# A change to a kernel

A Trainium2 kernel in raw Bass. Each change is traced through the code before it is run; then its result is given, and at the end why.

## The inputs

From the reference program:

~~~python
kernel_name = 'mk_seq_preln_d1_jaxref_r8_e99c20'
~~~

The reference program's inputs, by name, type and shape:

~~~text
L0_attn_hidden_size: float32 [2, 1024, 512]
L0_attn_Wq_c: float32 [192, 512]
L0_attn_bq_c: float32 [192]
L0_attn_Wq_up: float32 [6144, 192]
L0_attn_bq_up: float32 [6144]
L0_attn_Wkv_c: float32 [128, 512]
L0_attn_bkv_c: float32 [128]
L0_attn_Wkv_up: float32 [8192, 64]
L0_attn_bkv_up: float32 [8192]
L0_attn_Wo: float32 [512, 128]
L0_attn_bo: float32 [512]
L0_ffn_k0: bool [512, 512]
L0_ffn_s0: float32 []
L0_ffn_k1: bool [512, 512]
L0_ffn_s1: float32 []
L0_ffn_k2: bool [512, 512]
L0_ffn_s2: float32 []
~~~

## The kernel

This version passes the check below. Parts that the changes do not touch are left out, as marked.

~~~python
from contextlib import ExitStack
import numpy as np
import concourse.bass as bass
from concourse import mybir
F32 = mybir.dt.float32
F32R = mybir.dt.float32r
U8 = mybir.dt.uint8
ACT = mybir.ActivationFunctionType
ALU = mybir.AluOpType
AX = mybir.AxisListType
ds = bass.ds
P = 128
NH = 32
NOPE, ROPE, VH = 128, 64, 128
QHEAD = NOPE + ROPE
QL, KVL = 192, 64
QB = QL - P
HID = 512
KT = HID // P
BATCH, SEQ = 2, 1024
TOK = BATCH * SEQ
TT = TOK // P
BLK = 512
NB = TOK // BLK
UN = BLK // P
KEYT = SEQ // P
NG = NB * NH
EPS = 1e-5
SCALE = float(1.0 / np.sqrt(QHEAD))
EXC = round(HID * 0.8)
INH = float(np.float32(-0.8 / (1.0 - 0.8)))
R_WK, R_BK, R_BQ, R_QR, R_N = 256, 320, 321, 322, 450
HG = 4
def f32(ap):
    return ap.bitcast(F32)
def prepare(nc, dram, keep):
    with ExitStack() as ctx:
        sb = lambda n, s, d=F32: ctx.enter_context(nc.sbuf_tensor(n, s, d))
        ps = lambda n: ctx.enter_context(nc.psum_tensor(n, [P, 512], F32))
        sem = lambda n: ctx.enter_context(nc.semaphore(n))
        raw = [sb(f"raw{i}", [P, HG, R_N]) for i in range(2)]
        full = sb("w_full", [P, HG, 2, P])
        high = sb("w_high", [P, HG, 2, P], F32R)
        split = [sb(f"w_split{i}", [P, HG, 3, P], F32R) for i in range(2)]
        wcA, wcB, bqk = sb("wcA", [P, NH]), sb("wcB", [P, NH]), sb("bqk", [P, NH])
        bqr = sb("bqr", [P, NH])
        x_all = sb("x_all", [P, TT, HID])
        xn, xnT = sb("xn", [P, UN, HID]), sb("xnT", [P, KT, BLK])
        wqc, wkvc = sb("wqc", [P, KT, 2 * P]), sb("wkvc", [P, KT, P])
        pb = sb("proj_bias", [P, 3])
        st, mv = sb("st", [P, UN, 6]), sb("mv", [P, UN, 2])
        std, rstd = sb("std", [P, UN]), sb("rstd", [P, UN])
        eps, ones, spare = sb("eps", [P, 1]), sb("ones", [P, P]), sb("spare_p", [P, 1])
        kvf, qaf, qbf = sb("kvf", [P, BLK]), sb("qaf", [P, TOK]), sb("qbf", [P, TOK])
        psA, psB, psC = ps("psA"), ps("psB"), ps("psC")
        psT = [ps("psT0"), ps("psT1")]
        psN = ps("psN")
        psE, psF = ps("psE"), ps("psF")
        raw_in = [sem(f"raw_in{i}") for i in range(2)]
        split_out = [sem(f"split_out{i}") for i in range(2)]
        bias_in, w_in, x_in, absorbed, emptied, full_done, split_done, const = (
            sem(n) for n in ("bias_in", "w_in", "x_in", "absorbed", "emptied", "full_done", "split_done", "const"))
        stats, std_done, rstd_done, xn_ready, xn_used, xnT_ready = (
            sem(n) for n in ("stats_p", "std_done", "rstd_done", "xn_ready", "xn_used", "xnT_ready"))
        proj_done, proj_out, part_high, n_done, n_high, n_out, c_done = (
            sem(n) for n in ("proj_done", "proj_out", "part_high", "n_done", "n_high", "n_out", "c_done"))
        groups = NH // HG
        W = 66
        vA = psE[:, 0:HG * W].rearrange("p (h c) -> p h c", c=W)
        vB = psF[:, 0:HG * W].rearrange("p (h c) -> p h c", c=W)
        vC = psF[:, HG * W:HG * (W + 2)].rearrange("p (h c) -> p h c", c=2)
        ident = keep["ident"]
        block = ctx.enter_context(nc.Block())
        def turns(eng, head, turn):
            head(0)
            with eng.Fori(0, NB - 1) as n:
                turn(n, n + 1)
            turn(NB - 1, None)
        @block.gpsimd
        def _(pool):
            for free in (emptied, proj_out, n_out, split_done, xn_used, xnT_ready, xnT_ready, *split_out):
                pool.sem_inc(free, 1)
            nc.gpsimd.memset(ident[:], 0.0).then_inc(const, 1)
            nc.gpsimd.memset(ones[:], 1.0).then_inc(const, 1)
            nc.gpsimd.memset(eps[:], EPS).then_inc(const, 1)
            pool.wait_ge(const, 3)
            nc.gpsimd.affine_select(out=ident[:], in_=ident[:], compare_op=ALU.not_equal, fill=1.0, base=0,
                                    pattern=[[-1, P]], channel_multiplier=1).then_inc(const, 1)
        @block.sync
        def _(sp):
            def load(g, i):
                sp.dma_start(raw[i][:], dram["raw"][g].rearrange("p (h c) -> p h c", h=HG)).then_inc(raw_in[i], 16)
            def load_x(n):
                if n:
                    sp.wait_ge(x_in, 16 * n)
                sp.dma_start(x_all[:, UN * n:UN * (n + 1), :],
                             dram["x"][n * BLK:(n + 1) * BLK, :].rearrange("(t p) d -> p t d", p=P)).then_inc(x_in, 16)
            def store(g, i):
                sp.dma_start(dram["weff"][g].rearrange("h p c -> p h c"),
                             f32(split[i][:].rearrange("p h t c -> p h (t c)"))).then_inc(split_out[i], 16)
            load_x(0)
            sp.dma_start(wkvc[:], dram["wkvcT"].rearrange("(k p) c -> p k c", p=P)).then_inc(w_in, 16)
            sp.dma_start(wqc[:], dram["wqcT"].rearrange("(k p) c -> p k c", p=P)).then_inc(w_in, 16)
            sp.dma_start(pb[:], dram["pb"]).then_inc(w_in, 16)
            load_x(1)
            load(0, 0)
            load(1, 1)
            sp.dma_start(bqr[P - ROPE:P, :], dram["bqrT"]).then_inc(bias_in, 16)
            load_x(2)
            load_x(3)
            with sp.Fori(0, groups // 2 - 1) as g2:
                for i in range(2):
                    sp.wait_ge(split_done, 2 * g2 + i + 2)
                    store(2 * g2 + i, i)
                    load(2 * g2 + i + 2, i)
            for i in range(2):
                sp.wait_ge(split_done, groups + i)
                store(groups - 2 + i, i)
            for i in range(2):
                sp.wait_ge(split_out[i], 16 * (groups // 2) + 1)
        @block.tensor
        def _(pe):
            mm = nc.tensor.matmul
            def turned(n):
                for t in range(UN):
                    pe.wait_ge(xnT_ready, UN * n + t + 1)
                    pe.wait_ge(xn_ready, UN * n + t + 1)
                    for k in range(KT):
                        last = nc.tensor.transpose(psT[t % 2][:, k * P:(k + 1) * P], xn[:, t, k * P:(k + 1) * P], ident[:])
                    last.then_inc(xn_used, 1)
            def project(n):
                pe.wait_ge(xnT_ready, UN * n + UN + 2)
                pe.wait_ge(proj_out, 3 * n + 1)
                for out, w, c in ((psA, wkvc, 0), (psB, wqc, 0), (psC, wqc, P)):
                    for k in range(KT):
                        last = mm(out[:], w[:, k, c:c + P], xnT[:, k, :], start=(k == 0), stop=(k == KT - 1))
                    last.then_inc(proj_done, 1)
            def absorb(n, i):
                pe.wait_ge(raw_in[i], 16 * n + 16)
                pe.wait_ge(emptied, 2 * n + i + 1)
                for h in range(HG):
                    right = raw[i][:, h, R_WK:R_WK + W]
                    mm(vA[:, h, :], raw[i][:, h, 0:P], right, start=True, stop=True)
                    mm(vB[:, h, :], raw[i][:, h, P:2 * P], right, start=True, stop=True)
                    last = mm(vC[0:KVL, h, :], raw[i][:, h, R_WK:R_BK], raw[i][:, h, R_BK:R_QR],
                              start=True, stop=True)
                last.then_inc(absorbed, 1)
            def head(n):
                pe.wait_ge(const, 4)
                turned(n)
                pe.wait_ge(w_in, 48)
            def turn(n, nxt):
                project(n)
                absorb(n, 0)
                if nxt is not None:
                    turned(nxt)
                pe.wait_ge(n_out, n + 1)
                pe.wait_ge(part_high, 3 * n + 1)
                absorb(n, 1)
                for u in range(UN):
                    last = nc.tensor.transpose(psN[:, u * KVL:(u + 1) * KVL], kvf[0:KVL, u * P:(u + 1) * P],
                                               ident[0:KVL, 0:KVL])
                last.then_inc(n_done, 1)
            turns(pe, head, turn)
            pe.wait_ge(emptied, groups + 1)
            pe.wait_ge(split_done, groups + 1)
            for t in range(TT):
                tok = slice(t * P, (t + 1) * P)
                out = psA[:, t * NH:(t + 1) * NH]
                mm(out, qaf[:, tok], wcA[:], start=True, stop=False)
                mm(out, qbf[0:QB, tok], wcB[0:QB, :], start=False, stop=False)
                last = mm(out, ones[:], bqk[:], start=False, stop=True)
            last.then_inc(c_done, 1)
        @block.scalar
        def _(act):
            def deviation(n):
                act.wait_ge(stats, 2 * UN * n + 2 * UN)
                nc.scalar.activation(std[:], mv[:, :, 1], ACT.Sqrt, bias=eps[:]).then_inc(std_done, 1)
            def read_turned(n):
                for t in range(UN):
                    act.wait_ge(xn_used, UN * n + t + 2)
                    nc.scalar.activation(xnT[:, :, t * P:(t + 1) * P], psT[t % 2][:].rearrange("p (k c) -> p k c", k=KT),
                                         ACT.Copy).then_inc(xnT_ready, 1)
            def read_absorbed(n, i):
                g = 2 * n + i
                act.wait_ge(absorbed, g + 1)
                act.wait_ge(split_done, g + 1)
                heads = ds(g * HG, HG)
                nc.scalar.activation(full[:, :, 0, 0:KVL], vA[:, :, 0:KVL], ACT.Copy, scale=SCALE)
                nc.scalar.activation(full[:, :, 1, 0:KVL], vB[:, :, 0:KVL], ACT.Copy, scale=SCALE)
                nc.scalar.activation(wcA[:, heads], vA[:, :, KVL], ACT.Copy, scale=SCALE)
                nc.scalar.activation(wcB[:, heads], vB[:, :, KVL], ACT.Copy, scale=SCALE)
                nc.scalar.activation(keep["beff"][0:KVL, heads], vC[0:KVL, :, 1], ACT.Copy,
                                     scale=SCALE).then_inc(emptied, 1)
            def head(n):
                act.wait_ge(const, 3)
                deviation(n)
                read_turned(n)
                act.wait_ge(w_in, 48)
            def turn(n, nxt):
                if nxt is not None:
                    deviation(nxt)
                tok = ds(n * BLK, BLK)
                act.wait_ge(n_out, n + 1)
                for j, (out, src) in enumerate(((kvf[:], psA), (qaf[:, tok], psB), (qbf[:, tok], psC))):
                    act.wait_ge(proj_done, 3 * n + j + 1)
                    nc.scalar.activation(out, src[:], ACT.Identity,
                                         bias=pb[:, j:j + 1]).then_inc(proj_out, 1)
                read_absorbed(n, 0)
                if nxt is not None:
                    read_turned(nxt)
                read_absorbed(n, 1)
            turns(act, head, turn)
        @block.vector
        def _(dve):
            v = nc.vector
            def norm(n):
                rows = lambda t: x_all[:, ds(UN * n + t, 1), :].rearrange("p o d -> p (o d)")
                dve.wait_ge(x_in, 16 * n + 16)
                v.memset(spare[:], 0.0)
                for t in range(UN):
                    v.bn_stats(st[:, t, :], rows(t)).then_inc(stats, 1)
                dve.wait_ge(stats, 2 * UN * n + UN)
                v.memset(spare[:], 0.0)
                for t in range(UN):
                    v.bn_aggr(mv[:, t, :], st[:, t, :]).then_inc(stats, 1)
                dve.wait_ge(std_done, n + 1)
                v.reciprocal(rstd[:], std[:]).then_inc(rstd_done, 1)
                dve.wait_ge(rstd_done, n + 1)
                dve.wait_ge(xn_used, UN * n + 1)
                for t in range(UN):
                    v.tensor_scalar(xn[:, t, :], rows(t), mv[:, t, 0:1], rstd[:, t:t + 1],
                                    ALU.subtract, ALU.mult).then_inc(xn_ready, 1)
            def split_latents(n):
                tok = ds(n * BLK, BLK)
                for j, (src, rows, hi, lo) in enumerate(((kvf[:], P, "kvTH", "kvTL"), (qaf[:, tok], P, "qaH", "qaL"),
                                                         (qbf[:, tok], QB, "qbH", "qbL"))):
                    dve.wait_ge(proj_out, 3 * n + j + 2)
                    v.tensor_copy(keep[hi][:, tok], src).then_inc(part_high, 1)
                    dve.wait_ge(part_high, 3 * n + j + 1)
                    v.tensor_tensor(keep[lo][0:rows, tok], src[0:rows], f32(keep[hi][0:rows, tok]), ALU.subtract)
            def split_absorbed(n, i):
                g = 2 * n + i
                dve.wait_ge(split_done, g + 1)
                heads = ds(g * HG, HG)
                dve.wait_ge(raw_in[i], 16 * n + 16)
                v.scalar_tensor_tensor(out=bqk[:, heads], in0=raw[i][:, :, R_BK], scalar=SCALE,
                                       in1=raw[i][:, :, R_BQ], op0=ALU.mult, op1=ALU.mult)
                v.tensor_scalar(full[:, :, :, KVL:P], raw[i][:, :, R_QR:R_N].rearrange("p h (s c) -> p h s c", s=2),
                                SCALE, None, ALU.mult).then_inc(full_done, 1)
                dve.wait_ge(emptied, g + 2)
                dve.wait_ge(full_done, 4 * g + 1)
                v.tensor_copy(high[:], full[:]).then_inc(full_done, 1)
                dve.wait_ge(split_out[i], 16 * n + 1)
                v.tensor_copy(split[i][:, :, 0, :], full[:, :, 0, :]).then_inc(full_done, 1)
                v.tensor_copy(split[i][0:QB, :, 2, :], full[0:QB, :, 1, :]).then_inc(full_done, 1)
                dve.wait_ge(full_done, 4 * g + 4)
                v.tensor_tensor(split[i][:, :, 1, :], full[:, :, 0, :], f32(high[:, :, 0, :]), ALU.subtract)
                v.tensor_tensor(split[i][QB:P, :, 2, :], full[QB:P, :, 1, :], f32(high[QB:P, :, 1, :]),
                                ALU.subtract).then_inc(split_done, 1)
            def turn(n, nxt):
                if nxt is not None:
                    norm(nxt)
                split_latents(n)
                split_absorbed(n, 0)
                split_absorbed(n, 1)
                dve.wait_ge(n_done, n + 1)
                four = psN[:, 0:UN * KVL].rearrange("p (u c) -> p u c", u=UN)
                kvn = keep["kvn"][:, ds(UN * n, UN), :]
                v.tensor_copy(kvn[:, :, 0:KVL], four).then_inc(n_high, 1)
                dve.wait_ge(n_high, n + 1)
                v.tensor_tensor(kvn[:, :, KVL:P], four, f32(kvn[:, :, 0:KVL]), ALU.subtract).then_inc(n_out, 1)
            turns(dve, norm, turn)
            dve.wait_ge(bias_in, 16)
            v.tensor_scalar(keep["beff"][KVL:P, :], bqr[KVL:P, :], SCALE, None, ALU.mult)
            dve.wait_ge(c_done, 1)
            v.tensor_copy(keep["c_all"][:].rearrange("p (n h u) -> p n u h", n=NB, h=NH),
                          psA[:].rearrange("p (n u h) -> p n u h", n=NB, h=NH))
def event(g, k):
    if isinstance(g, int):
        if g == -1:
            return 1
        if g == NG or (g == NG - 1 and k > 6):
            return 9 * g + k - 3
    return 9 * g + k - 2
def bank(g, k, par):
    return event(g, k) % 2 if isinstance(g, int) else (par + k) % 2
def attention(nc, dram, keep):
    with ExitStack() as ctx:
        sb = lambda n, s, d=F32: ctx.enter_context(nc.sbuf_tensor(n, s, d))
        sem = lambda n: ctx.enter_context(nc.semaphore(n))
# ... lines 292 to 298 left out
        PTH = [sb(f"PTH{i}", [P, KEYT, BLK], F32R) for i in range(2)]
        PTL = [sb(f"PTL{i}", [P, KEYT, BLK], F32R) for i in range(2)]
# ... lines 301 to 303 left out
        bv, ones = sb("bv", [NH, VH]), sb("ones_row", [NH, BLK])
        unit = sb("unit_tile", [P, VH])
        S = ctx.enter_context(nc.psum_tensor("S", [P, 2, SEQ], F32))
        X = ctx.enter_context(nc.psum_tensor("X", [P, 2, BLK], F32))
        O = ctx.enter_context(nc.psum_tensor("O", [P, BLK], F32))
        V = ctx.enter_context(nc.psum_tensor("V", [P, BLK], F32))
# ... lines 310 to 318 left out
        ident = keep["ident"]
        block = ctx.enter_context(nc.Block())
        def steps(eng, body, after=2):
# ... lines 322 to 331 left out
        def exists(g):
            return not isinstance(g, int) or 0 <= g < NG
        def turns(g, par):
            return g // 2 + 1 if isinstance(g, int) else (g - par) // 2 + 1
        @block.sync
        def _(sp):
            def load(g, weights, par):
                if not isinstance(g, int) or g >= 2:
                    sp.wait_ge(x_filled, event(g - 3, 6))
                sp.dma_start(f32(weff[par][:].rearrange("p t c -> p (t c)")), weights).then_inc(weff_in[par], 16)
            load(0, dram["weff_h"][0], 0)
            load(1, dram["weff_h"][1], 1)
            two_on = dram["weff_h"][2:NH]
            sp.dma_start(bv[:], dram["bv"]).then_inc(bv_in, 16)
            sp.dma_start(keep["x0"][:], dram["x"][0:BLK, :].rearrange("(t p) d -> p t d", p=P)).then_inc(ffn_in, 16)
            sp.dma_start(keep["wo"][:], dram["woT"]).then_inc(ffn_in, 16)
            sp.dma_start(keep["bo"][:], dram["bo"].partition_broadcast(P)).then_inc(ffn_in, 16)
            for j in range(3):
                sp.dma_start(keep["flags"][:, j], dram[f"k{j}"].rearrange("(k p) n -> p k n", p=P)).then_inc(ffn_in, 16)
                sp.dma_start(keep["sc"][:, j:j + 1], dram[f"s{j}"].partition_broadcast(P)).then_inc(ffn_in, 16)
            def body(g, b, h, par):
                if exists(g - 1):
                    last = 1 - par
                    sp.wait_ge(recip_ready, g)
                    with nc.allow_non_contiguous_dma(reason="512 numbers, turned from columns into a row"):
                        sp.dma_start(dram["row"][last].rearrange("(u p) -> p u", p=P),
                                     recip[:, last * UN:(last + 1) * UN]).then_inc(recip_out, 16)
                    sp.wait_ge(recip_out, 16 * g)
                    sp.dma_start(recip_row[last][:], dram["row"][last].partition_broadcast(P)).then_inc(row_in[last], 16)
                if exists(g + 2):
                    load(g + 2, two_on[h] if not isinstance(g, int) else dram["weff_h"][(h + 2) % NH], par)
            steps(sp, body, after=1)
# ... lines 364 to 382 left out
                    nc.gpsimd.tensor_scalar(keep["w0"][:], keep["flags"][:, 0], 2.0, -1.0, ALU.mult, ALU.add)
                if b == 3:
                    for t in range(UN):
                        nc.gpsimd.tensor_tensor(keep["x0"][:, t, :], keep["x0"][:, t, :], keep["bo"][:], ALU.add)
# ... lines 387 to 570 left out
            def low_q(g, h, par):
                dve.wait_ge(high_out, event(g, 6))
                v.scalar_tensor_tensor(out=qeL[1 - par][:], in0=X[:, bank(g, 6, par), :], scalar=keep["beff"][:, ds(h, 1)],
                                       in1=f32(qeH[1 - par][:]), op0=ALU.add, op1=ALU.subtract).then_inc(low_out, 1)
# ... lines 575 to 621 left out
def feed_forward(nc, dram, keep):
    with ExitStack() as ctx:
        sb = lambda n, s, d=F32: ctx.enter_context(nc.sbuf_tensor(n, s, d))
        ps = lambda n: ctx.enter_context(nc.psum_tensor(n, [P, 512], F32))
        sem = lambda n: ctx.enter_context(nc.semaphore(n))
        x0, flags, wo, bo, sc, row2, eps = (keep[n] for n in ("x0", "flags", "wo", "bo", "sc", "row2", "eps4"))
        w = [keep["w0"], sb("ffn_w1", [P, KT, HID], F32R), sb("ffn_w2", [P, KT, HID], F32R)]
        sc2, spare = sb("sc2", [P, 3]), sb("spare", [P, 1])
# ... lines 630 to 636 left out
        L = [ps(f"L{i}") for i in range(4)]
        C = [ps(f"C{i}") for i in range(4)]
        x_in = [sem(f"x1_in{n}") for n in range(NB)]
# ... lines 640 to 644 left out
        ident = keep["ident"]
        block = ctx.enter_context(nc.Block())
        def turns(eng, head, tail):
            head(0)
            with eng.Fori(0, NB - 1) as n:
                tail(n, n + 1)
            tail(NB - 1, None)
        @block.sync
        def _(sp):
            for n in range(1, NB):
                sp.dma_start(x1[:, UN * n:UN * (n + 1), :],
                             dram["x"][n * BLK:(n + 1) * BLK, :].rearrange("(t p) d -> p t d", p=P)).then_inc(x_in[n], 16)
            with sp.Fori(0, NB) as n:
                sp.wait_ge(y_done, UN * n + UN + 1)
                sp.dma_start(dram["out"][ds(n * BLK, BLK), :].rearrange("(t p) d -> p t d", p=P), y[:]).then_inc(stored, 16)
            sp.wait_ge(stored, 16 * NB + 1)
        @block.gpsimd
        def _(pool):
            for free in (stored, y_done):
                pool.sem_inc(free, 1)
            for n in range(1, NB):
                if n < 3:
                    for k in range(KT):
                        last = nc.gpsimd.tensor_scalar(w[n][:, k, :], flags[:, n, k, :], row2[:, k, 0:1], row2[:, k, 1:2],
                                                       ALU.mult, ALU.add)
                    last.then_inc(w_ready, 1)
                pool.wait_ge(x_in[n], 16)
                for t in range(UN * n, UN * (n + 1)):
                    last = nc.gpsimd.tensor_tensor(x1[:, t, :], x1[:, t, :], bo[:], ALU.add)
                last.then_inc(x_bo, 1)
        @block.tensor
        def _(pe):
            mm = nc.tensor.matmul
            def project(n):
                pe.wait_ge(vs_ready, n + 1)
                for t in range(UN):
                    mm(C[t][:], vs[:, t * P:(t + 1) * P], wo[:], start=True, stop=True).then_inc(projected, 1)
            def turn(n):
                pe.wait_ge(normed, UN * n + UN)
                for k in range(KT):
                    for t in range(UN):
                        last = nc.tensor.transpose(C[k][:, t * P:(t + 1) * P], xn2[:, t, k * P:(k + 1) * P], ident[:])
                    last.then_inc(turned, 1)
            def hidden(layer):
                for m in range(KT):
                    cols = slice(m * P, (m + 1) * P)
                    for k in range(KT):
                        mm(L[m][:], w[layer][:, k, cols], aH[layer][:, k, :], start=(k == 0), stop=False)
                        last = mm(L[m][:], w[layer][:, k, cols], aL[layer][:, k, :], start=False, stop=(k == KT - 1))
                    last.then_inc(layers_done, 1)
            def head(n):
                project(n)
                turn(n)
            def tail(n, nxt):
                pe.wait_ge(y_done, UN * n + 1)
                pe.wait_ge(split_in, KT * n + KT)
                hidden(0)
                if nxt is not None:
                    project(nxt)
                pe.wait_ge(w_ready, 1)
                pe.wait_ge(split_h, 2 * KT * n + KT)
                hidden(1)
                if nxt is not None:
                    turn(nxt)
                pe.wait_ge(w_ready, 2)
                pe.wait_ge(split_h, 2 * KT * n + 2 * KT)
                for t in range(UN):
                    tok = slice(t * P, (t + 1) * P)
                    for k in range(KT):
                        mm(L[t][:], aH[2][:, k, tok], w[2][:, k, :], start=(k == 0), stop=False)
                        last = mm(L[t][:], aL[2][:, k, tok], w[2][:, k, :], start=False, stop=(k == KT - 1))
                    last.then_inc(layers_done, 1)
            turns(pe, head, tail)
        @block.scalar
        def _(act):
            def copy_sum(n):
                nc.scalar.activation(vs[:], keep["vsum"][:, ds(n * BLK, BLK)], ACT.Copy).then_inc(vs_ready, 1)
            def deviation(n):
                act.wait_ge(stats, 2 * UN * n + 2 * UN)
                nc.scalar.activation(std[:], mv[:, :, 1], ACT.Sqrt, bias=eps[:]).then_inc(std_done, 1)
            def high(n):
                for k in range(KT):
# ... lines 727 to 737 left out
            def head(n):
                copy_sum(n)
                deviation(n)
                high(n)
                act.wait_ge(const, 1)
            def tail(n, nxt):
                if nxt is not None:
                    act.wait_ge(projected, UN * nxt)
                    copy_sum(nxt)
                relu(n, 0)
                if nxt is not None:
                    deviation(nxt)
                relu(n, 1)
                if nxt is not None:
                    high(nxt)
# ... lines 753 to 757 left out
            def norm(n):
                first = isinstance(n, int) and n == 0
                if not first:
                    dve.wait_ge(x_bo, n)
                for t in range(UN):
                    row_t = x1[:, ds(UN * n + t, 1), :].rearrange("p o d -> p (o d)")
                    dve.wait_ge(projected, UN * n + t + 1)
                    v.tensor_tensor(row_t, C[t][:], x0[:, t, :] if first else row_t, ALU.add).then_inc(summed, 1)
                dve.wait_ge(summed, UN * n + UN)
                v.memset(spare[:], 0.0)
                for t in range(UN):
                    v.bn_stats(st[:, t, :], x1[:, ds(UN * n + t, 1), :].rearrange("p o d -> p (o d)")).then_inc(stats, 1)
                dve.wait_ge(stats, 2 * UN * n + UN)
                v.memset(spare[:], 0.0)
                for t in range(UN):
                    v.bn_aggr(mv[:, t, :], st[:, t, :]).then_inc(stats, 1)
                dve.wait_ge(std_done, n + 1)
                v.reciprocal(rstd[:], std[:]).then_inc(rstd_done, 1)
                dve.wait_ge(rstd_done, n + 1)
                for t in range(UN):
                    v.tensor_scalar(xn2[:, t, :], x1[:, ds(UN * n + t, 1), :].rearrange("p o d -> p (o d)"),
                                    mv[:, t, 0:1], rstd[:, t:t + 1], ALU.subtract, ALU.mult).then_inc(normed, 1)
# ... lines 780 to 788 left out
            def head(n):
                norm(n)
                low(n)
# ... lines 792 to 805 left out
def layer(nc, dram):
    with ExitStack() as ctx:
        sb = lambda c, n, s, d=F32: c.enter_context(nc.sbuf_tensor(n, s, d))
        keep = {"ident": sb(ctx, "ident", [P, P]), "vsum": sb(ctx, "vsum", [P, TOK])}
        keep |= {
            "x0": sb(ctx, "x0", [P, UN, HID]), "wo": sb(ctx, "wo", [P, HID]), "bo": sb(ctx, "bo", [P, HID]),
            "flags": sb(ctx, "flags", [P, 3, KT, HID], U8), "sc": sb(ctx, "sc", [P, 3]),
            "w0": sb(ctx, "ffn_w0", [P, KT, HID], F32R), "row": sb(ctx, "row", [P, KT]),
# ... lines 814 to 817 left out
                "beff": sb(inner, "beff", [P, NH]), "c_all": sb(inner, "c_all", [P, NG * UN]),
                "kvTH": sb(inner, "kvTH", [P, TOK], F32R), "kvTL": sb(inner, "kvTL", [P, TOK], F32R),
                "kvn": sb(inner, "kvn", [P, TT, P], F32R),
                "qaH": sb(inner, "qaH", [P, TOK], F32R), "qaL": sb(inner, "qaL", [P, TOK], F32R),
                "qbH": sb(inner, "qbH", [P, TOK], F32R), "qbL": sb(inner, "qbL", [P, TOK], F32R),
# ... lines 823 to 826 left out
def laid_out(a):
    t = lambda n: np.asarray(a["L0_attn_" + n])
    wq = t("Wq_up").reshape(NH, QHEAD, QL)
    bq = t("bq_up").reshape(NH, QHEAD)
    wkv = t("Wkv_up").reshape(NH, NOPE + VH, KVL)
    bkv = t("bkv_up").reshape(NH, NOPE + VH)
    twice = np.r_[0:P, P:QL, P:QL]
    raw = np.concatenate([wq[:, :NOPE][:, :, twice], wkv[:, :NOPE], bkv[:, :NOPE, None], bq[:, :NOPE, None],
                          wq[:, NOPE:].transpose(0, 2, 1)[:, 0:P],
                          wq[:, NOPE:].transpose(0, 2, 1)[:, np.r_[P:QL, P:QL]]], axis=2)
    wvT = wkv[:, NOPE:].transpose(0, 2, 1)
    bqc = t("bq_c")
    out = {
        "x": t("hidden_size").reshape(TOK, HID),
        "raw": raw.reshape(NH // HG, HG, P, R_N).transpose(0, 2, 1, 3).reshape(NH // HG, P, HG * R_N),
        "bqrT": bq[:, NOPE:].T,
        "wqcT": t("Wq_c").T[:, twice], "wkvcT": t("Wkv_c").T,
        "pb": np.stack([t("bkv_c"), bqc[:P], bqc[np.r_[P:QL, P:QL]]], axis=1),
        "wv": np.concatenate([wvT, wvT], axis=1), "bv": bkv[:, NOPE:],
        "woT": t("Wo").T, "bo": t("bo"),
# ... lines 847 to 851 left out
def kernel(**inputs):
# ... lines 853 to 856 left out
    dram = {n: nc.dram_tensor("in_" + n, v.shape, mybir.dt.from_np(v.dtype), kind="ExternalInput").ap()
            for n, v in arrays.items()}
    dram["out"] = nc.dram_tensor("out", (TOK, HID), F32, kind="ExternalOutput").ap()
    dram["weff"] = nc.dram_tensor("weff_scratch", (NH // HG, HG, P, 3 * P), F32, kind="Internal").ap()
    dram["weff_h"] = dram["weff"].rearrange("g h p c -> (g h) p c")
    dram["row"] = nc.dram_tensor("row_scratch", (2, BLK), F32, kind="Internal").ap()
# ... lines 863 to 866 left out
~~~

## The check

Each version is built for the chip and then run in the instruction-level simulator with its race detector on. The run must end, and the outputs must be finite and agree with the reference within bounds. A version can fail by a data race, a semaphore race, a deadlock, NaN or inf, wrong values, a read of memory that it has not written, or a refusal by the build. The simulator fills memory that was never written with NaN and refuses most reads of bytes that still belong to an earlier tile.

## Change 1, to the kernel above

~~~diff
--- before.py
+++ after.py
@@ -29,7 +29,11 @@
 SCALE = float(1.0 / np.sqrt(QHEAD))
 EXC = round(HID * 0.8)
 INH = float(np.float32(-0.8 / (1.0 - 0.8)))
-R_WK, R_BK, R_BQ, R_QR, R_N = 256, 320, 321, 322, 450
+R_WK = QL
+R_BK = R_WK + KVL
+R_BQ = R_BK + 1
+R_QR = R_BQ + 1
+R_N = R_QR + 2 * ROPE
 HG = 4
 def f32(ap):
     return ap.bitcast(F32)
@@ -40,35 +44,39 @@
         sem = lambda n: ctx.enter_context(nc.semaphore(n))
         raw = [sb(f"raw{i}", [P, HG, R_N]) for i in range(2)]
         full = sb("w_full", [P, HG, 2, P])
-        high = sb("w_high", [P, HG, 2, P], F32R)
         split = [sb(f"w_split{i}", [P, HG, 3, P], F32R) for i in range(2)]
-        wcA, wcB, bqk = sb("wcA", [P, NH]), sb("wcB", [P, NH]), sb("bqk", [P, NH])
-        bqr = sb("bqr", [P, NH])
+        wcA, wcB, bqk, bqr = (sb(n, [P, NH]) for n in ("wcA", "wcB", "bqk", "bqr"))
+        wcAH, wcAL, wcBHL = (sb(n, [P, NH], F32R) for n in ("wcAH", "wcAL", "wcBHL"))
+        scales = sb("scales", [P, HG, 2, ROPE])
         x_all = sb("x_all", [P, TT, HID])
-        xn, xnT = sb("xn", [P, UN, HID]), sb("xnT", [P, KT, BLK])
-        wqc, wkvc = sb("wqc", [P, KT, 2 * P]), sb("wkvc", [P, KT, P])
+        xn, xnH, xnL = keep["x0"], keep["w0"], sb("xnL", [P, KT, BLK], F32R)
+        cT = xn[0:NH].rearrange("p t d -> p (t d)")
+        wl = sb("w_latent", [P, KT, 3 * P])
+        wlH, wlL = sb("w_latentH", [P, KT, 3 * P], F32R), sb("w_latentL", [P, KT, 3 * P], F32R)
         pb = sb("proj_bias", [P, 3])
         st, mv = sb("st", [P, UN, 6]), sb("mv", [P, UN, 2])
         std, rstd = sb("std", [P, UN]), sb("rstd", [P, UN])
-        eps, ones, spare = sb("eps", [P, 1]), sb("ones", [P, P]), sb("spare_p", [P, 1])
-        kvf, qaf, qbf = sb("kvf", [P, BLK]), sb("qaf", [P, TOK]), sb("qbf", [P, TOK])
+        eps, ones, spare, bsum = (sb(n, [P, 1]) for n in ("eps", "ones", "spare_p", "bqk_sum"))
+        kvf, qaf, qbf = sb("kvf", [P, BLK]), sb("qaf", [P, BLK]), sb("qbf", [P, BLK])
         psA, psB, psC = ps("psA"), ps("psB"), ps("psC")
         psT = [ps("psT0"), ps("psT1")]
         psN = ps("psN")
         psE, psF = ps("psE"), ps("psF")
         raw_in = [sem(f"raw_in{i}") for i in range(2)]
         split_out = [sem(f"split_out{i}") for i in range(2)]
-        bias_in, w_in, x_in, absorbed, emptied, full_done, split_done, const = (
-            sem(n) for n in ("bias_in", "w_in", "x_in", "absorbed", "emptied", "full_done", "split_done", "const"))
-        stats, std_done, rstd_done, xn_ready, xn_used, xnT_ready = (
-            sem(n) for n in ("stats_p", "std_done", "rstd_done", "xn_ready", "xn_used", "xnT_ready"))
-        proj_done, proj_out, part_high, n_done, n_high, n_out, c_done = (
-            sem(n) for n in ("proj_done", "proj_out", "part_high", "n_done", "n_high", "n_out", "c_done"))
+        bias_in, w_in, x_in, absorbed, emptied, rope_done, half_done, split_done, const = (
+            sem(n) for n in ("bias_in", "w_in", "x_in", "absorbed", "emptied", "rope_done", "half_done", "split_done", "const"))
+        stats, std_done, rstd_done, xn_ready, xn_used, xnH_ready, xnL_ready, wlH_ready, wlL_ready = (
+            sem(n) for n in ("stats_p", "std_done", "rstd_done", "xn_ready", "xn_used", "xnH_ready", "xnL_ready",
+                             "wlH_ready", "wlL_ready"))
+        proj_done, proj_out, latent_low, n_done, n_high, n_out = (
+            sem(n) for n in ("proj_done", "proj_out", "latent_low", "n_done", "n_high", "n_out"))
+        wc_high, wc_ready, bsum_done, bsum_out, cT_done, cT_out, c_done = (
+            sem(n) for n in ("wc_high", "wc_ready", "bsum_done", "bsum_out", "cT_done", "cT_out", "c_done"))
         groups = NH // HG
         W = 66
         vA = psE[:, 0:HG * W].rearrange("p (h c) -> p h c", c=W)
         vB = psF[:, 0:HG * W].rearrange("p (h c) -> p h c", c=W)
-        vC = psF[:, HG * W:HG * (W + 2)].rearrange("p (h c) -> p h c", c=2)
         ident = keep["ident"]
         block = ctx.enter_context(nc.Block())
         def turns(eng, head, turn):
@@ -78,14 +86,30 @@
             turn(NB - 1, None)
         @block.gpsimd
         def _(pool):
-            for free in (emptied, proj_out, n_out, split_done, xn_used, xnT_ready, xnT_ready, *split_out):
+            for free in (emptied, proj_out, latent_low, n_out, split_done, xn_used, xnL_ready, xnL_ready, *split_out):
                 pool.sem_inc(free, 1)
             nc.gpsimd.memset(ident[:], 0.0).then_inc(const, 1)
             nc.gpsimd.memset(ones[:], 1.0).then_inc(const, 1)
             nc.gpsimd.memset(eps[:], EPS).then_inc(const, 1)
-            pool.wait_ge(const, 3)
+            nc.gpsimd.memset(scales[:], SCALE).then_inc(const, 1)
+            pool.wait_ge(const, 4)
             nc.gpsimd.affine_select(out=ident[:], in_=ident[:], compare_op=ALU.not_equal, fill=1.0, base=0,
                                     pattern=[[-1, P]], channel_multiplier=1).then_inc(const, 1)
+            pool.wait_ge(wlH_ready, 1)
+            nc.gpsimd.tensor_tensor(wlL[:], wl[:], f32(wlH[:]), ALU.subtract).then_inc(wlL_ready, 1)
+            def scale_rope(n, i):
+                pool.wait_ge(raw_in[i], 16 * n + 16)
+                pool.wait_ge(split_done, 2 * n + i + 1)
+                nc.gpsimd.tensor_tensor(full[:, :, :, KVL:P], raw[i][:, :, R_QR:R_N].rearrange("p h (s c) -> p h s c", s=2),
+                                        scales[:], ALU.mult).then_inc(rope_done, 1)
+            with pool.Fori(0, NB) as n:
+                scale_rope(n, 0)
+                tok = ds(n * BLK, BLK)
+                for j, (src, rows, part) in enumerate(((kvf, P, "kvT"), (qaf, P, "qa"), (qbf, QB, "qb"))):
+                    pool.wait_ge(proj_out, 3 * n + j + 2)
+                    nc.gpsimd.tensor_tensor(keep[part + "L"][0:rows, tok], src[0:rows, :], f32(keep[part + "H"][0:rows, tok]),
+                                            ALU.subtract).then_inc(latent_low, 1)
+                scale_rope(n, 1)
         @block.sync
         def _(sp):
             def load(g, i):
@@ -99,8 +123,7 @@
                 sp.dma_start(dram["weff"][g].rearrange("h p c -> p h c"),
                              f32(split[i][:].rearrange("p h t c -> p h (t c)"))).then_inc(split_out[i], 16)
             load_x(0)
-            sp.dma_start(wkvc[:], dram["wkvcT"].rearrange("(k p) c -> p k c", p=P)).then_inc(w_in, 16)
-            sp.dma_start(wqc[:], dram["wqcT"].rearrange("(k p) c -> p k c", p=P)).then_inc(w_in, 16)
+            sp.dma_start(wl[:], dram["wlT"].rearrange("(k p) c -> p k c", p=P)).then_inc(w_in, 16)
             sp.dma_start(pb[:], dram["pb"]).then_inc(w_in, 16)
             load_x(1)
             load(0, 0)
@@ -123,17 +146,20 @@
             mm = nc.tensor.matmul
             def turned(n):
                 for t in range(UN):
-                    pe.wait_ge(xnT_ready, UN * n + t + 1)
+                    pe.wait_ge(xnL_ready, UN * n + t + 1)
                     pe.wait_ge(xn_ready, UN * n + t + 1)
                     for k in range(KT):
                         last = nc.tensor.transpose(psT[t % 2][:, k * P:(k + 1) * P], xn[:, t, k * P:(k + 1) * P], ident[:])
                     last.then_inc(xn_used, 1)
             def project(n):
-                pe.wait_ge(xnT_ready, UN * n + UN + 2)
+                pe.wait_ge(xnL_ready, UN * n + UN + 2)
                 pe.wait_ge(proj_out, 3 * n + 1)
-                for out, w, c in ((psA, wkvc, 0), (psB, wqc, 0), (psC, wqc, P)):
+                for j, out in enumerate((psA, psB, psC)):
+                    c = slice(j * P, (j + 1) * P)
                     for k in range(KT):
-                        last = mm(out[:], w[:, k, c:c + P], xnT[:, k, :], start=(k == 0), stop=(k == KT - 1))
+                        mm(out[:], wlH[:, k, c], xnH[:, k, :], start=(k == 0), stop=False)
+                        mm(out[:], wlH[:, k, c], xnL[:, k, :], start=False, stop=False)
+                        last = mm(out[:], wlL[:, k, c], xnH[:, k, :], start=False, stop=(k == KT - 1))
                     last.then_inc(proj_done, 1)
             def absorb(n, i):
                 pe.wait_ge(raw_in[i], 16 * n + 16)
@@ -141,35 +167,40 @@
                 for h in range(HG):
                     right = raw[i][:, h, R_WK:R_WK + W]
                     mm(vA[:, h, :], raw[i][:, h, 0:P], right, start=True, stop=True)
-                    mm(vB[:, h, :], raw[i][:, h, P:2 * P], right, start=True, stop=True)
-                    last = mm(vC[0:KVL, h, :], raw[i][:, h, R_WK:R_BK], raw[i][:, h, R_BK:R_QR],
-                              start=True, stop=True)
+                    last = mm(vB[:, h, :], raw[i][:, h, P:R_BK], right, start=True, stop=True)
                 last.then_inc(absorbed, 1)
             def head(n):
-                pe.wait_ge(const, 4)
+                pe.wait_ge(const, 5)
                 turned(n)
-                pe.wait_ge(w_in, 48)
+                pe.wait_ge(wlL_ready, 1)
             def turn(n, nxt):
                 project(n)
                 absorb(n, 0)
                 if nxt is not None:
                     turned(nxt)
                 pe.wait_ge(n_out, n + 1)
-                pe.wait_ge(part_high, 3 * n + 1)
+                pe.wait_ge(proj_out, 3 * n + 2)
                 absorb(n, 1)
                 for u in range(UN):
                     last = nc.tensor.transpose(psN[:, u * KVL:(u + 1) * KVL], kvf[0:KVL, u * P:(u + 1) * P],
                                                ident[0:KVL, 0:KVL])
                 last.then_inc(n_done, 1)
             turns(pe, head, turn)
-            pe.wait_ge(emptied, groups + 1)
-            pe.wait_ge(split_done, groups + 1)
-            for t in range(TT):
-                tok = slice(t * P, (t + 1) * P)
-                out = psA[:, t * NH:(t + 1) * NH]
-                mm(out, qaf[:, tok], wcA[:], start=True, stop=False)
-                mm(out, qbf[0:QB, tok], wcB[0:QB, :], start=False, stop=False)
-                last = mm(out, ones[:], bqk[:], start=False, stop=True)
+            pe.wait_ge(wc_ready, 1)
+            mm(psA[0:NH, 0:1], bqk[:], ones[:], start=True, stop=True).then_inc(bsum_done, 1)
+            pe.wait_ge(latent_low, 3 * NB + 1)
+            banks = (psB, psC, psT[0], psT[1])
+            for n in range(NB):
+                tok, out = slice(n * BLK, (n + 1) * BLK), banks[n][0:NH, :]
+                mm(out, wcAH[:], keep["qaH"][:, tok], start=True, stop=False)
+                mm(out, wcAH[:], keep["qaL"][:, tok], start=False, stop=False)
+                mm(out, wcAL[:], keep["qaH"][:, tok], start=False, stop=False)
+                mm(out, wcBHL[:], keep["qbH"][:, tok], start=False, stop=False)
+                mm(out, wcBHL[0:QB, :], keep["qbL"][0:QB, tok], start=False, stop=True).then_inc(cT_done, 1)
+            for n in range(NB):
+                pe.wait_ge(cT_out, n + 1)
+                for t in range(UN * n, UN * (n + 1)):
+                    last = nc.tensor.transpose(psE[:, t * NH:(t + 1) * NH], cT[:, t * P:(t + 1) * P], ident[0:NH, 0:NH])
             last.then_inc(c_done, 1)
         @block.scalar
         def _(act):
@@ -179,38 +210,47 @@
             def read_turned(n):
                 for t in range(UN):
                     act.wait_ge(xn_used, UN * n + t + 2)
-                    nc.scalar.activation(xnT[:, :, t * P:(t + 1) * P], psT[t % 2][:].rearrange("p (k c) -> p k c", k=KT),
-                                         ACT.Copy).then_inc(xnT_ready, 1)
+                    nc.scalar.activation(xnH[:, :, t * P:(t + 1) * P], psT[t % 2][:].rearrange("p (k c) -> p k c", k=KT),
+                                         ACT.Copy).then_inc(xnH_ready, 1)
             def read_absorbed(n, i):
                 g = 2 * n + i
                 act.wait_ge(absorbed, g + 1)
                 act.wait_ge(split_done, g + 1)
                 heads = ds(g * HG, HG)
                 nc.scalar.activation(full[:, :, 0, 0:KVL], vA[:, :, 0:KVL], ACT.Copy, scale=SCALE)
-                nc.scalar.activation(full[:, :, 1, 0:KVL], vB[:, :, 0:KVL], ACT.Copy, scale=SCALE)
+                nc.scalar.activation(full[0:QB, :, 1, 0:KVL], vB[0:QB, :, 0:KVL], ACT.Copy, scale=SCALE)
                 nc.scalar.activation(wcA[:, heads], vA[:, :, KVL], ACT.Copy, scale=SCALE)
-                nc.scalar.activation(wcB[:, heads], vB[:, :, KVL], ACT.Copy, scale=SCALE)
-                nc.scalar.activation(keep["beff"][0:KVL, heads], vC[0:KVL, :, 1], ACT.Copy,
+                nc.scalar.activation(wcB[0:QB, heads], vB[0:QB, :, KVL], ACT.Copy, scale=SCALE)
+                nc.scalar.activation(keep["beff"][0:KVL, heads], vB[QB:P, :, KVL + 1], ACT.Copy,
                                      scale=SCALE).then_inc(emptied, 1)
             def head(n):
-                act.wait_ge(const, 3)
+                act.wait_ge(w_in, 32)
+                nc.scalar.activation(wlH[:], wl[:], ACT.Copy).then_inc(wlH_ready, 1)
+                act.wait_ge(const, 4)
                 deviation(n)
                 read_turned(n)
-                act.wait_ge(w_in, 48)
             def turn(n, nxt):
                 if nxt is not None:
                     deviation(nxt)
                 tok = ds(n * BLK, BLK)
                 act.wait_ge(n_out, n + 1)
-                for j, (out, src) in enumerate(((kvf[:], psA), (qaf[:, tok], psB), (qbf[:, tok], psC))):
+                act.wait_ge(latent_low, 3 * n + 1)
+                for j, (out, src, hi) in enumerate(((kvf, psA, "kvTH"), (qaf, psB, "qaH"), (qbf, psC, "qbH"))):
                     act.wait_ge(proj_done, 3 * n + j + 1)
-                    nc.scalar.activation(out, src[:], ACT.Identity,
-                                         bias=pb[:, j:j + 1]).then_inc(proj_out, 1)
+                    nc.scalar.activation(out[:], src[:], ACT.Identity, bias=pb[:, j:j + 1])
+                    nc.scalar.activation(keep[hi][:, tok], src[:], ACT.Identity, bias=pb[:, j:j + 1]).then_inc(proj_out, 1)
                 read_absorbed(n, 0)
                 if nxt is not None:
                     read_turned(nxt)
                 read_absorbed(n, 1)
             turns(act, head, turn)
+            act.wait_ge(bsum_done, 1)
+            nc.scalar.activation(bsum[0:NH, :], psA[0:NH, 0:1], ACT.Copy).then_inc(bsum_out, 1)
+            act.wait_ge(bsum_out, 1)
+            for n, out in enumerate((psB, psC, psT[0], psT[1])):
+                act.wait_ge(cT_done, n + 1)
+                nc.scalar.activation(cT[:, n * BLK:(n + 1) * BLK], out[0:NH, :], ACT.Identity,
+                                     bias=bsum[0:NH, :]).then_inc(cT_out, 1)
         @block.vector
         def _(dve):
             v = nc.vector
@@ -231,38 +271,38 @@
                 for t in range(UN):
                     v.tensor_scalar(xn[:, t, :], rows(t), mv[:, t, 0:1], rstd[:, t:t + 1],
                                     ALU.subtract, ALU.mult).then_inc(xn_ready, 1)
-            def split_latents(n):
-                tok = ds(n * BLK, BLK)
-                for j, (src, rows, hi, lo) in enumerate(((kvf[:], P, "kvTH", "kvTL"), (qaf[:, tok], P, "qaH", "qaL"),
-                                                         (qbf[:, tok], QB, "qbH", "qbL"))):
-                    dve.wait_ge(proj_out, 3 * n + j + 2)
-                    v.tensor_copy(keep[hi][:, tok], src).then_inc(part_high, 1)
-                    dve.wait_ge(part_high, 3 * n + j + 1)
-                    v.tensor_tensor(keep[lo][0:rows, tok], src[0:rows], f32(keep[hi][0:rows, tok]), ALU.subtract)
+            def low_turned(n):
+                for t in range(UN):
+                    dve.wait_ge(xnH_ready, UN * n + t + 1)
+                    at = (slice(None), slice(None), slice(t * P, (t + 1) * P))
+                    v.tensor_tensor(xnL[at], psT[t % 2][:].rearrange("p (k c) -> p k c", k=KT), f32(xnH[at]),
+                                    ALU.subtract).then_inc(xnL_ready, 1)
             def split_absorbed(n, i):
                 g = 2 * n + i
-                dve.wait_ge(split_done, g + 1)
                 heads = ds(g * HG, HG)
                 dve.wait_ge(raw_in[i], 16 * n + 16)
                 v.scalar_tensor_tensor(out=bqk[:, heads], in0=raw[i][:, :, R_BK], scalar=SCALE,
                                        in1=raw[i][:, :, R_BQ], op0=ALU.mult, op1=ALU.mult)
-                v.tensor_scalar(full[:, :, :, KVL:P], raw[i][:, :, R_QR:R_N].rearrange("p h (s c) -> p h s c", s=2),
-                                SCALE, None, ALU.mult).then_inc(full_done, 1)
+                dve.wait_ge(rope_done, g + 1)
                 dve.wait_ge(emptied, g + 2)
-                dve.wait_ge(full_done, 4 * g + 1)
-                v.tensor_copy(high[:], full[:]).then_inc(full_done, 1)
                 dve.wait_ge(split_out[i], 16 * n + 1)
-                v.tensor_copy(split[i][:, :, 0, :], full[:, :, 0, :]).then_inc(full_done, 1)
-                v.tensor_copy(split[i][0:QB, :, 2, :], full[0:QB, :, 1, :]).then_inc(full_done, 1)
-                dve.wait_ge(full_done, 4 * g + 4)
-                v.tensor_tensor(split[i][:, :, 1, :], full[:, :, 0, :], f32(high[:, :, 0, :]), ALU.subtract)
-                v.tensor_tensor(split[i][QB:P, :, 2, :], full[QB:P, :, 1, :], f32(high[QB:P, :, 1, :]),
+                high, low = split[i][:, :, 0, :], split[i][:, :, 1, :]
+                v.tensor_copy(high, full[:, :, 0, :]).then_inc(half_done, 1)
+                v.tensor_copy(split[i][0:QB, :, 2, :], full[0:QB, :, 1, :]).then_inc(half_done, 1)
+                dve.wait_ge(half_done, 2 * g + 1)
+                v.tensor_tensor(low, full[:, :, 0, :], f32(high), ALU.subtract)
+                dve.wait_ge(half_done, 2 * g + 2)
+                v.tensor_tensor(split[i][QB:P, :, 2, :], full[0:QB, :, 1, :], f32(split[i][0:QB, :, 2, :]),
                                 ALU.subtract).then_inc(split_done, 1)
+            def head(n):
+                norm(n)
+                low_turned(n)
             def turn(n, nxt):
                 if nxt is not None:
                     norm(nxt)
-                split_latents(n)
                 split_absorbed(n, 0)
+                if nxt is not None:
+                    low_turned(nxt)
                 split_absorbed(n, 1)
                 dve.wait_ge(n_done, n + 1)
                 four = psN[:, 0:UN * KVL].rearrange("p (u c) -> p u c", u=UN)
@@ -270,12 +310,18 @@
                 v.tensor_copy(kvn[:, :, 0:KVL], four).then_inc(n_high, 1)
                 dve.wait_ge(n_high, n + 1)
                 v.tensor_tensor(kvn[:, :, KVL:P], four, f32(kvn[:, :, 0:KVL]), ALU.subtract).then_inc(n_out, 1)
-            turns(dve, norm, turn)
+            turns(dve, head, turn)
+            dve.wait_ge(emptied, groups + 1)
+            v.tensor_copy(wcAH[:], wcA[:]).then_inc(wc_high, 1)
+            v.tensor_copy(wcBHL[0:QB, :], wcB[0:QB, :]).then_inc(wc_high, 1)
+            dve.wait_ge(wc_high, 2)
+            v.tensor_tensor(wcAL[:], wcA[:], f32(wcAH[:]), ALU.subtract)
+            v.tensor_tensor(wcBHL[QB:P, :], wcB[0:QB, :], f32(wcBHL[0:QB, :]), ALU.subtract).then_inc(wc_ready, 1)
             dve.wait_ge(bias_in, 16)
             v.tensor_scalar(keep["beff"][KVL:P, :], bqr[KVL:P, :], SCALE, None, ALU.mult)
             dve.wait_ge(c_done, 1)
             v.tensor_copy(keep["c_all"][:].rearrange("p (n h u) -> p n u h", n=NB, h=NH),
-                          psA[:].rearrange("p (n u h) -> p n u h", n=NB, h=NH))
+                          psE[:].rearrange("p (n u h) -> p n u h", n=NB, h=NH))
 def event(g, k):
     if isinstance(g, int):
         if g == -1:
@@ -655,13 +701,13 @@
                 sp.dma_start(x1[:, UN * n:UN * (n + 1), :],
                              dram["x"][n * BLK:(n + 1) * BLK, :].rearrange("(t p) d -> p t d", p=P)).then_inc(x_in[n], 16)
             with sp.Fori(0, NB) as n:
-                sp.wait_ge(y_done, UN * n + UN + 1)
+                sp.wait_ge(y_done, UN * n + 2 * UN)
                 sp.dma_start(dram["out"][ds(n * BLK, BLK), :].rearrange("(t p) d -> p t d", p=P), y[:]).then_inc(stored, 16)
             sp.wait_ge(stored, 16 * NB + 1)
         @block.gpsimd
         def _(pool):
-            for free in (stored, y_done):
-                pool.sem_inc(free, 1)
+            pool.sem_inc(stored, 1)
+            pool.sem_inc(y_done, UN)
             for n in range(1, NB):
                 if n < 3:
                     for k in range(KT):
@@ -685,10 +731,14 @@
                     for t in range(UN):
                         last = nc.tensor.transpose(C[k][:, t * P:(t + 1) * P], xn2[:, t, k * P:(k + 1) * P], ident[:])
                     last.then_inc(turned, 1)
-            def hidden(layer):
+            def hidden(layer, ready, base, free=None):
                 for m in range(KT):
                     cols = slice(m * P, (m + 1) * P)
+                    if free is not None:
+                        pe.wait_ge(y_done, free + m)
                     for k in range(KT):
+                        if m == 0:
+                            pe.wait_ge(ready, base + k + 1)
                         mm(L[m][:], w[layer][:, k, cols], aH[layer][:, k, :], start=(k == 0), stop=False)
                         last = mm(L[m][:], w[layer][:, k, cols], aL[layer][:, k, :], start=False, stop=(k == KT - 1))
                     last.then_inc(layers_done, 1)
@@ -696,21 +746,19 @@
                 project(n)
                 turn(n)
             def tail(n, nxt):
-                pe.wait_ge(y_done, UN * n + 1)
-                pe.wait_ge(split_in, KT * n + KT)
-                hidden(0)
+                hidden(0, split_in, KT * n, free=UN * n + 1)
                 if nxt is not None:
                     project(nxt)
                 pe.wait_ge(w_ready, 1)
-                pe.wait_ge(split_h, 2 * KT * n + KT)
-                hidden(1)
+                hidden(1, split_h, 2 * KT * n)
                 if nxt is not None:
                     turn(nxt)
                 pe.wait_ge(w_ready, 2)
-                pe.wait_ge(split_h, 2 * KT * n + 2 * KT)
                 for t in range(UN):
                     tok = slice(t * P, (t + 1) * P)
                     for k in range(KT):
+                        if t == 0:
+                            pe.wait_ge(split_h, 2 * KT * n + KT + k + 1)
                         mm(L[t][:], aH[2][:, k, tok], w[2][:, k, :], start=(k == 0), stop=False)
                         last = mm(L[t][:], aL[2][:, k, tok], w[2][:, k, :], start=False, stop=(k == KT - 1))
                     last.then_inc(layers_done, 1)
@@ -831,7 +879,7 @@
     wkv = t("Wkv_up").reshape(NH, NOPE + VH, KVL)
     bkv = t("bkv_up").reshape(NH, NOPE + VH)
     twice = np.r_[0:P, P:QL, P:QL]
-    raw = np.concatenate([wq[:, :NOPE][:, :, twice], wkv[:, :NOPE], bkv[:, :NOPE, None], bq[:, :NOPE, None],
+    raw = np.concatenate([wq[:, :NOPE], wkv[:, :NOPE], bkv[:, :NOPE, None], bq[:, :NOPE, None],
                           wq[:, NOPE:].transpose(0, 2, 1)[:, 0:P],
                           wq[:, NOPE:].transpose(0, 2, 1)[:, np.r_[P:QL, P:QL]]], axis=2)
     wvT = wkv[:, NOPE:].transpose(0, 2, 1)
@@ -840,7 +888,7 @@
         "x": t("hidden_size").reshape(TOK, HID),
         "raw": raw.reshape(NH // HG, HG, P, R_N).transpose(0, 2, 1, 3).reshape(NH // HG, P, HG * R_N),
         "bqrT": bq[:, NOPE:].T,
-        "wqcT": t("Wq_c").T[:, twice], "wkvcT": t("Wkv_c").T,
+        "wlT": np.concatenate([t("Wkv_c").T, t("Wq_c").T[:, twice]], axis=1),
         "pb": np.stack([t("bkv_c"), bqc[:P], bqc[np.r_[P:QL, P:QL]]], axis=1),
         "wv": np.concatenate([wvT, wvT], axis=1), "bv": bkv[:, NOPE:],
         "woT": t("Wo").T, "bo": t("bo"),
~~~

### Trace

1. The hunks in order.
- Constants: `R_WK..R_N` become 192, 256, 257, 258, 386.
- Buffers: `high`, `xnT`, `wqc`, `wkvc` go. `xn`, `xnH`, `cT` live in `keep["x0"]`, `keep["w0"]`. `xnL`, `wl/wlH/wlL`, `wcAH/wcAL/wcBHL`, `scales`, `bsum` arrive, and `qaf/qbf` shrink to one block. Semaphores are renamed.
- Pool: `scales`, `wlL`, `scale_rope` and the latent lows are added.
- SP: one weight DMA replaces two.
- PE: three-term `project`, `vC` folded into `vB`, a new c tail over psA, psB, psC, psT, psE.
- ACT: `wlH`, `xnH`, double latent writes, `bsum`, `cT`.
- DVE: `low_turned`, a shorter `split_absorbed`, the `wc` splits.
- FFN: `y_done` starts at UN, and PE waits are finer.
- Host: `raw` without the repeat, `wlT`.

2. Layout. `raw` is 192+64+1+1+64+64 = 386 columns, equal to `R_N`. The stationary `raw[i][:, h, P:R_BK]` is columns 128:256, which is 64 Wq columns and then 64 Wk columns. So rows 0:64 of `vB` hold the old B part, and rows 64:128 hold Wk^T times (Wk, bk, bq). `vB[QB:P, :, KVL + 1]` is column 65, Wk^T bq, the same as the old `vC[...,1]`. The ACT output moves from partition 64 to 0, 64 rows wide, and each side starts on a quadrant. `wlT` is 128 + 256 = 384 columns, matching `slice(j * P, (j + 1) * P)` for kv, qa, qb.

3. Does space grow? Removed per partition: 4096 (`high`), 16384 (`xn`, `xnT`), 6144 (weights), 12288 (`qaf`, `qbf`), 2048 (`raw`), 508 (`ones`). Added: 18432, 8192, 2048, 384 and a few bytes. It shrinks by about 12 KiB.

4. Startup. `const` is incremented by four memsets, then by `affine_select` behind `pool.wait_ge(const, 4)`; ACT's 4 covers `eps` and PE's 5 covers `ident`. `w_in` gets two DMAs, and `act.wait_ge(w_in, 32)` is the full sum. `wlH_ready` leads Pool to `wlL_ready`, on which PE waits before `project(0)`. Pool's waits come after all its `sem_inc`s and memsets, so no cycle forms here.

5. The psT ring. Two free counts on `xnL_ready`; PE tile t waits `UN * n + t + 1`. For n=0, t=0 and 1 need 1 and 2 (free); t=2 needs 3, meaning DVE finished tile 0. DVE's `low_turned` reads `psT[t % 2]` after `xnH_ready`, so ACT's read of that bank is over before DVE's starts. ACT may read tile 1 in psT1 while DVE reads psT0, which are different banks. Can ACT touch tile 2 early? `xn_used >= 4` needs the PE transposes, which needed DVE. No PSUM bank is shared in time.

6. `xnH`/`xnL` reuse. ACT rewrites `xnH` in `read_turned(nxt)`, after waiting `proj_done` 3n+3 in the same turn, so `project(n)` has read it. DVE rewrites `xnL` only after `xnH_ready` for nxt, which follows. `project(n)` waits `UN * n + UN + 2`: at n=0, 6 = 2+4; at n=3, 18 = 2+16. DVE's read of the old `xnH` precedes that project. These are closed by `act.wait_ge(proj_done, 3 * n + j + 1)`.

7. Latents. ACT writes `kvf` and then `kvTH`, incrementing on the second; the Trainium skill's TensorE page gives ScalarE a strict FIFO queue. Pool waits `proj_out` 3n+j+2: for n=0, 2, 3, 4 with one free count. Is the one-block `kvf` overwritten too soon? ACT waits `n_out` n+1 (PE transposed it, DVE read psN) and `latent_low` 3n+1 (Pool's three subtractions of block n-1). At n=3 that is 10 = 1+9. PE's replacement wait `proj_out, 3 * n + 2` covers `kvf`. Pool touches only SBUF here, as the hardware demands.

8. `full`, `raw`, `split`. Pool's rope write waits `split_done` g+1, so group g-1 has been read. ACT's waits the same and writes columns 0:64 against Pool's 64:128. DVE waits `rope_done` g+1 and `emptied` g+2. `full[QB:P, :, 1, 0:KVL]` is now unwritten; who reads it? Both index-2 lines read `full[0:QB, :, 1, :]`, so nobody. The low goes to `split[i][QB:P, :, 2, :]` from two inputs both starting at partition 0, so the VectorE page's differing-quadrant hazard does not arise. All three 128-column parts of `split` are written before `store`. `half_done` rises by two per group: waits 1, 2 at g=0 and 15, 16 at g=7. `raw` reload follows `split_done`, which follows Pool, PE and DVE reads.

9. A cycle among Pool, ACT, DVE, PE? At n=0 Pool does rope 0, waits for the latents, then rope 1 waits `split_done >= 2`. ACT's latents need `project(0)`. Then `absorb(0,0)`, `read_absorbed(0,0)` and `split_absorbed(0,0)` run, giving `split_done` 2. PE's `turned(1)` stops at t=2 until DVE's `low_turned(1)`, which stands directly after `split_absorbed(0,0)`. ACT's `read_turned(1)` stands after `read_absorbed(0,0)`. DVE's earlier `norm(1)` needs `deviation(1)`, first in ACT's turn. Middle trips repeat this; the last has neither. Progress holds.

10. The c tail. DVE waits `emptied` 9 = groups+1, splits `wcA` and `wcB`, and fills `wcBHL` rows 0:64 with the high and 64:128 with the low, behind `wc_high, 2`. `qbH` rows 64:128 repeat 0:64 because of `twice`, so `wcBHL` against `qbH` gives hi·H + lo·H, and the next line adds hi·`qbL` over 64 rows. The A terms are H·H, H·L, L·H. `bsum` is the per-head sum of `bqk`, [32, 1], formerly summed through `ones[P, P]`. Outputs are [32, 512], one bank each.

11. Bank reuse there: psA, psB, psC were last read by ACT before the final `emptied`; psT was last read by DVE before `project(3)`; psE by ACT before `emptied`. PE reaches them through `wc_ready` and `xnL_ready`. `cT` overwrites `xn` rows 0:32; its last readers were `turned(3)`, which ACT waited for through `xn_used`. The transposes give psE [128, 32] per t, 16·32 = 512 columns, so the `c_all` copy keeps its order. `latent_low` 13 covers `qaH` too, because Pool waited `proj_out` first.

12. FFN. `y_done` begins at 4. PE's n=0 waits are 1..4 (free); n=1, m waits 5+m, output tile m of block 0. SP at n=0 waits 8 = 4+4. `hidden(1)` at m=0 overwrites L[0] once `split_h` says k=0 is split; L[1..3] come after all four k. The output layer behaves the same. The producers in `low`, `relu`, `split` and the rest of `tail` are left out; the old totals `KT * n + KT` and `2 * KT * n + KT` fit one count per k, but the lines are not seen.

13. Does the loan of `x0` and `w0` clash with attention? Its SP reloads `x0` and its Pool rewrites `w0` in a later `nc.Block()`; within `prepare` nothing else names them, and both are made in the first `keep` dictionaries.

14. No fault was found. The riskiest new access is DVE's second read of psT alongside ACT's, closed by `dve.wait_ge(xnH_ready, UN * n + t + 1)` and `pe.wait_ge(xnL_ready, UN * n + t + 1)`. The remaining doubt is the unseen per-k counting in the FFN. The forecast is a pass.

Verdict before the run: it passes the check (chance of passing: 80 in 100).

### Result

The version passed the check.

## Why change 1 passed

A near version failed with a data race:

~~~text
RaceCondition: Single-core race (core 0)
READ(scales) without proper synchronization with prior op WRITE(scales) which is Pool instruction #8, but this READ is only synchronized with Pool instructions through #7.
Prior Instruction I-65 :  PL Memset out=[dt.float32@scales_set:[[512, 128], [1, 512]]] mode=Const constant=1033096506 
Current Instruction I-87 :  PL TensorTensor wait:S[split_done]>=R[Pool_tmp_84] out=[dt.float32@w_full_set+64:[[1024, 128], [128, 8], [1, 64]]] in=[dt.float32@raw0_set+258:[[1544, 128], [386, 4], [1, 128]], dt.float32@scales_set:[[512, 128], [1, 512]]] op=AluOpType.mult  update:S[rope_done]++1
~~~

From that version to this one:

~~~diff
--- before.py
+++ after.py
@@ -92,6 +92,6 @@
             nc.gpsimd.memset(ones[:], 1.0).then_inc(const, 1)
             nc.gpsimd.memset(eps[:], EPS).then_inc(const, 1)
-            nc.gpsimd.memset(scales[:], SCALE)
-            pool.wait_ge(const, 3)
+            nc.gpsimd.memset(scales[:], SCALE).then_inc(const, 1)
+            pool.wait_ge(const, 4)
             nc.gpsimd.affine_select(out=ident[:], in_=ident[:], compare_op=ALU.not_equal, fill=1.0, base=0,
                                     pattern=[[-1, P]], channel_multiplier=1).then_inc(const, 1)
@@ -171,5 +171,5 @@
                 last.then_inc(absorbed, 1)
             def head(n):
-                pe.wait_ge(const, 4)
+                pe.wait_ge(const, 5)
                 turned(n)
                 pe.wait_ge(wlL_ready, 1)
@@ -227,5 +227,5 @@
                 act.wait_ge(w_in, 32)
                 nc.scalar.activation(wlH[:], wl[:], ACT.Copy).then_inc(wlH_ready, 1)
-                act.wait_ge(const, 3)
+                act.wait_ge(const, 4)
                 deviation(n)
                 read_turned(n)
~~~

The change moves the rope scaling from DVE, which used the immediate `SCALE`, to Pool, where `scale_rope` multiplies by a tile, `scales[:]`. That tile is written by a Pool memset and read by a later Pool `tensor_tensor`. The place that could most easily break is this pair on one queue: the Trainium skill's GPSIMD page says consecutive Pool instructions are no barrier between Q7 cores, and asks for a wait on the producer's completion where a reader's partitions were written by a different core. Both instructions here span partitions 0 to 127, so that page's case does not arise; the race detector asks for the wait all the same.

Here the memset carries `.then_inc(const, 1)` and Pool runs `pool.wait_ge(const, 4)` before `affine_select` and everything after it. Four memsets feed `const` by then, so 4 can be met only when all four are done, `scales` included.

The near version had `nc.gpsimd.memset(scales[:], SCALE)` with no increment and `pool.wait_ge(const, 3)`. Its message names that memset, I-65, as Pool instruction #8, and the `scale_rope` multiply, I-87, as synchronized only through #7. I-87 waited on `split_done`, which did not cover the memset.

The rule comes from the message: program order on Pool does not order the read after the write. The other two waits rise by one only because `const` gained an increment: PE's 5 still includes `affine_select`, and ACT's 4 still includes `eps`.

On a chip. No chip run of this version is shown, and a pass in the simulator leaves that open.

The trace in hindsight. The forecast was right. Step 4 comes nearest to deciding it: it counts four memsets behind `pool.wait_ge(const, 4)` and gives each waiter its value. It does not say that this wait also protects `scales` for `scale_rope`, and step 8 checks the rope write against `full` without asking who orders the read of `scales`; step 14 names psT as the riskiest access instead.

Step 3 is recounted: removed 41468 bytes, added 29056 plus a few, so about 12 KiB less, as stated. Step 12 rested on left-out lines for the per-k counts of `split_in` and `split_h`; the pass settles that doubt for the simulator.

To carry over. When a constant scalar on one engine becomes a Pool memset tile read by a later Pool instruction, check that a Pool wait that covers the memset, as the one on `const` does here, or an explicit drain stands before the read; Pool's program order does not supply it.
